# A change to a kernel

A Trainium2 kernel in raw Bass for eight cores. Each change is traced through the code before it is run; then its result is given, and at the end why.

## The inputs

From the reference program:

~~~python
kernel_name = 'mk_prb_d1_jaxref_4096_321ca8'
def setup_inputs(seed: int = 0):
    np.random.seed(seed)
    _w = jnp.asarray
    def _L0_attn_setup():
        import jax, jax.numpy as jnp
        import numpy as np
        H = 4096
        NH = 32
        QR = 1536
        KVR = 512
        RD = 64
        ND = 128
        VD = 128
        QK = RD + ND
        EPS = 1e-06
        THETA = 10000.0
        B, S = (2, 1024)
        def rmsnorm(x, w):
            norm = jnp.sqrt(jnp.sum(x * x, axis=-1, keepdims=True)) * x.shape[-1] ** (-0.5)
            return x / (norm + EPS) * w
        def rope_cos_sin(seq_len):
            inv_freq = 1.0 / THETA ** (jnp.arange(0, RD, 2, dtype=jnp.float32) / RD)
            t = jnp.arange(seq_len, dtype=jnp.float32)
            freqs = jnp.outer(t, inv_freq)
            emb = jnp.concatenate([freqs, freqs], -1)
            return (jnp.cos(emb), jnpp_cos_sin_dummy() if False else jnp.sin(emb))
        def rotate_half(x):
            x1, x2 = jnp.split(x, 2, axis=-1)
            return jnp.concatenate([-x2, x1], axis=-1)
        key = jax.random.key(seed)
        ks = jax.random.split(key, 8)
        sc = 0.02
        return {'hidden_states': jax.random.normal(ks[0], (B, S, H), jnp.float32), 'w_qa': jax.random.normal(ks[1], (H, QR), jnp.float32) * sc, 'g_qa': jnp.ones((QR,), jnp.float32), 'w_qb': jax.random.normal(ks[2], (QR, NH * QK), jnp.float32) * sc, 'w_kva': jax.random.normal(ks[3], (H, KVR + RD), jnp.float32) * sc, 'g_kva': jnp.ones((KVR,), jnp.float32), 'w_kvb': jax.random.normal(ks[4], (KVR, NH * (ND + VD)), jnp.float32) * sc, 'w_o': jax.random.normal(ks[5], (NH * VD, H), jnp.float32) * sc}
    _L0_attn_in = _L0_attn_setup()
    def _L0_ffn_setup():
        import jax, jax.numpy as jnp
        import numpy as np
        OUT, IN, RANK = (4096, 4096, 1024)
        B, T = (4, 4096)
        key = jax.random.key(seed)
        kx, ku, ks, kv = jax.random.split(key, 4)
        x = jax.random.normal(kx, (B, T, IN), dtype=jnp.float32)
        U = jax.random.normal(ku, (OUT, RANK), dtype=jnp.float32) / np.sqrt(OUT)
        S = jax.random.uniform(ks, (RANK,), dtype=jnp.float32, minval=0.1, maxval=10.0)
        S = jnp.sort(S)[::-1]
        V = jax.random.normal(kv, (IN, RANK), dtype=jnp.float32) / np.sqrt(IN)
        return {'x': x, 'U': U, 'S': S, 'V': V}
    _L0_ffn_in = _L0_ffn_setup()
    _d = {
        "L0_attn_hidden_states": _L0_attn_in["hidden_states"],
        "L0_attn_w_qa": _L0_attn_in["w_qa"],
        "L0_attn_g_qa": _L0_attn_in["g_qa"],
        "L0_attn_w_qb": _L0_attn_in["w_qb"],
        "L0_attn_w_kva": _L0_attn_in["w_kva"],
        "L0_attn_g_kva": _L0_attn_in["g_kva"],
        "L0_attn_w_kvb": _L0_attn_in["w_kvb"],
        "L0_attn_w_o": _L0_attn_in["w_o"],
        "L0_ffn_U": _L0_ffn_in["U"],
        "L0_ffn_S": _L0_ffn_in["S"],
        "L0_ffn_V": _L0_ffn_in["V"],
    }
    _x0 = _d["L0_attn_hidden_states"]
    _d["L0_attn_hidden_states"] = jax.random.normal(jax.random.fold_in(jax.random.key(seed), 1), (2, 4096, 4096), dtype=_x0.dtype)
    del _x0
    return _d
~~~

## The kernel

This version passes the check below. Parts that the changes do not touch are left out, as marked.

~~~python
import itertools
import math
import numpy as np
from contextlib import ExitStack
import concourse.bass as bass
import concourse.mybir as mybir
from concourse.bass_utils import run_bass_kernel_spmd
F32 = mybir.dt.float32
BF16 = mybir.dt.bfloat16
AF = mybir.ActivationFunctionType
ALU = mybir.AluOpType
AX = mybir.AxisListType
class Cfg:
    def __init__(self, D=4096, QR=1536, KVR=512, NH=32, RANK=1024,
# ... lines 15 to 20 left out
        self.QRC = QR // 128
# ... lines 22 to 33 left out
        self.SCALE = self.QK ** (-0.5)
        assert T_own % 512 == 0 and T_batch % 256 == 0
FULL = Cfg()
# ... lines 37 to 52 stand in the diff
        return 2 * p - 1 if k else 2 * p
    return p if name == "V" and k >= 4 else p + 1
def side_unit(p, i):
    for s in sorted(START):
        name, k = START[s]
        if s <= i < s + steps_of(name):
            who = owner(p, s)
            if 0 <= who < (2 * NPAIR if name == "l" else NPAIR):
                return name, who, 0 if name == "l" else k, i - s
    return None
def ends(p, i):
# ... lines 64 to 83 stand in the diff
        "kv_mm", "cs_mm", "ncs_done", "z_done", "mean_done", "sq_done", "add_done", "fold_done", "zsq_done",
        "zs_mm", "xs_mm", "rot_mm", "msq_done", "var_done", "chain", "d_done", "kc_done",
        "rcos_done", "rsin_done", "rsum_done", "kr_done", "krd_done",
        "qv_mm", "red_done", "csq_mm", "ncq_done", "q_ev", "qsq_done", "zq_mm", "qchain",
# ... lines 88 to 96 stand in the diff
    nc = bass.Bass("TRN2", target_bir_lowering=False)
    C = cfg
    def din(name, shape):
        return nc.dram_tensor(name, list(shape), F32, kind="ExternalInput").ap()
    NT, NO, DC, NH, KS = C.TSB, C.TSO, C.DC, C.NH, C.KS
    TO, TB = C.T_own, C.T_batch
    QRC, KVC, RC, NQC = C.QRC, C.KVC, C.RC, C.NQC
# ... lines 104 to 110 stand in the diff
    xo_in = din("xo", (TO, C.D))
    wkva_in = din("wkva", (128, DC * 640))
    wqv_in = din("wqv", (NW, 128, DC * 128))
    gs_in = din("gs", (128, QRC + KVC + RC))
    tab_in = din("tab", (NKN, 64, 1024))
    own_tab_in = din("own_tab", (128, 2 * TO))
    perm2_in = din("perm2d", (128, 128))
    wq_in = din("wq", (NPAIR, 128, QRC * 384))
# ... lines 119 to 124 left out
    with ExitStack() as top:
        E = top.enter_context
        S = {n: E(nc.semaphore(n)) for n in SEMS}
        BASE = 16512
        def at(off, name, cols, dt, parts=128):
            return nc.alloc_sbuf_tensor_at(name, [parts, cols], dt, offset=BASE + off)
        class Area:
            def __init__(self, off):
                self.off = off
            def put(self, name, cols, dt):
                t = at(self.off, name, cols, dt)
                self.off += -(-cols * (4 if dt is F32 else 2) // 32) * 32
                return t
# ... lines 138 to 140 left out
        ones_bf = a.put("ones_bf", 128, BF16)
# ... lines 142 to 152 left out
        A_MB, A_LV, A_T, A_COS, A_X, A_W = 83456, 87552, 91648, 100864, 104960, 170496
# ... lines 154 to 158 left out
        sin2 = at(A_COS + 2 * TO, "sin2", TO, BF16)
# ... lines 160 to 183 left out
        zs_ps = p1.enter_context(nc.psum_tensor("zsps", [128, 512], F32))
        xs_ps = p1.enter_context(nc.psum_tensor("xsps", [128, 512], F32))
# ... lines 186 to 195 left out
        qnope = [a.put(f"qnope{i}", 2048, BF16) for i in range(2)]
        qr = [a.put(f"qr{i}", 1024, BF16) for i in range(2)]
        qraw = a.put("qraw", 1024, BF16)
        qcos = a.put("qcos", 1024, BF16)
        qsin = a.put("qsin", 1024, BF16)
        sqt = [a.put(f"sqt{i}", 1024, BF16) for i in range(2)]
        qsq2 = a.put("qsq2", 1024, BF16)
        kfold = a.put("kfold", 1024, BF16)
        qfold = a.put("qfold", 1024, BF16)
        rfold = a.put("rfold", 512, BF16)
        A_TAIL = a.off
        PT = [a.put(f"PT{i}", 1024, BF16) for i in range(4)]
        acc = a.put("acc", 1024, F32)
        hl = a.put("hl", 2048, BF16)
        avraw = a.put("avraw", 1024, F32)
# ... lines 211 to 217 stand in the diff
        gbias = [gbuf[:, 10:11], gbuf[:, 11:12]]
        p3 = ExitStack()
        s_ps = p3.enter_context(nc.psum_tensor("sps", [128, 2048], F32))
        av_ps = p3.enter_context(nc.psum_tensor("avps", [128, 1024], F32))
# ... lines 222 to 226 left out
        assert A_X + 65536 + 8192 <= A_TAIL
# ... lines 228 to 230 left out
        out_ps = [p4.enter_context(nc.psum_tensor(f"outps{i}", [128, 512], F32)) for i in range(4)]
# ... lines 232 to 240 left out
            e.wait_ge(S[f"w_in{tile_slot(m)}"], 16 * ((m - 2) // 4 + 1 if m >= 2 else 1))
        def unit_bank(u):
            if u < HEAD and u % 3:
# ... lines 244 to 254 stand in the diff
            return max(4 * u, 2) if u < HEAD else 4 * u + 2
        def key_slot(p, g):
            return (NKN * p + g) % KSLOTS * 1024
        def unit_home(name, who, k):
            if name == "K":
                s = key_slot(who, k)
                return kring[:, s:s + 512], kring[:, s + 512:s + 1024]
            if name == "V":
                return vring[:, k * 1024:k * 1024 + 512], vring[:, k * 1024 + 512:(k + 1) * 1024]
            if name == "n":
                t = qnope[who % 2]
                return t[:, k * 512:k * 512 + 512], t[:, 1024 + k * 512:1536 + k * 512]
            return qraw[:, 0:512], qraw[:, 512:1024]
        def pool_program(e):
# ... lines 269 to 290 left out
            for m in range(NW):
                if 2 <= m < 6:
                    e.wait_ge(S["kv_mm"], 5 * NKN)
# ... lines 294 to 300 left out
            def load_wq(p):
                if p >= 1:
                    e.wait_ge(S["sd_mm"], all_of(UNIT["n", p - 1, 1]))
                e.dma_start(out=wq[:], in_=wq_in[p]).then_inc(S["wq_in"], 16)
            def load_wk(p):
                if p >= 1:
                    e.wait_ge(S["sd_mm"], all_of(UNIT["K", p - 1, NKN - 1]))
                e.dma_start(out=wk[:], in_=wk_in[p]).then_inc(S["wk_in"], 16)
            def load_wv(p):
                if p >= 1:
                    e.wait_ge(S["sd_mm"], all_of(UNIT["V", p - 1, NKN - 1]))
# ... lines 312 to 376 left out
        def vector_program(e):
# ... lines 378 to 490 left out
            def column_sums(m):
# ... lines 492 to 494 left out
                e.tensor_reduce(red[m % 2][:], ring[tile_slot(m)][:].rearrange("p (c m) -> p m c", c=DC),
                                axis=AX.X, op=ALU.add).then_inc(S["red_done"], 1)
# ... lines 497 to 508 left out
            for n in range(2 * QRC):
                if n == 4:
                    e.wait_ge(S["krs_mm"], 1)
                    e.reduce_max(krm, rot_ps[:], axis=AX.X).then_inc(S["krm_done"], 1)
# ... lines 513 to 522 left out
            for hf in range(2):
                e.wait_ge(S["qchain"], 4 * hf + 2)
                e.scalar_tensor_tensor(rqB[hf][:], vtmp[:] if hf else tA[:], C.EPS_RMS, rqB[hf][:],
                                       ALU.mult, ALU.add).then_inc(S["qd_done"], 1)
            for n in range(2 * QRC, 2 * NW):
# ... lines 528 to 530 left out
                if n == 2 * QRC:
                    e.wait_ge(S["zq_mm"], 2 * QRC)
# ... lines 533 to 536 left out
                e.scalar_tensor_tensor(vtmp[:], mB[hf][:], ncq[:, m:m + 1], kvt[n % 4],
                                       ALU.mult, ALU.add).then_inc(S["vt_done"], 1)
                e.wait_ge(S["vt_done"], n + 1 - 2 * QRC)
                lo = (m - QRC) * TO + hf * 512
                e.scalar_tensor_tensor(h1sT[:, lo:lo + 512], vtmp[:], Sv[:, m - QRC:m - QRC + 1],
                                       lnv[hf][:], ALU.mult, ALU.mult).then_inc(S["q_ev"], 1)
                if hf == 0 and m + 1 < NW:
                    column_sums(m + 1)
                if n == 2 * QRC:
                    e.wait_ge(S["qchain"], 8)
                k = 3 * (n - 2 * QRC)
                for i in range(k, min(k + 3, 2 * QRC)):
# ... lines 549 to 589 stand in the diff
                    e.wait_ge(S["km_done"], (NKN - 1) * p + g - 1)
                e.tensor_tensor(kfold[:], kfold[:], sqt[g % 2][:], ALU.max
                                ).then_inc(S["km_done"], 1)
            def normalize(n):
                e.wait_ge(S["r_done"], n + 1)
# ... lines 595 to 597 left out
                if n >= 2 and not last:
                    e.wait_ge(S[f"o_out{n % 2}"], 16 * (n // 2))
# ... lines 600 to 619 stand in the diff
                e.scalar_tensor_tensor(gmax, gprod[:, 0:1], 1e-18, gprod[:, 1:2], ALU.max, ALU.max
# ... lines 621 to 627 stand in the diff
                if J % 32 == 0:
                    return
                e.wait_ge(S["exp_done"], J + 1)
                done = next(sums)
                if J % 32 > 1:
                    e.wait_ge(S["acc_done"], done)
                elif J > 32:
                    e.wait_ge(S["hl_done"], J // 32 * 2)
                e.tensor_tensor(acc[:], PT[(J - 1) % 4][:] if J % 32 == 1 else acc[:], PT[J % 4][:],
                                ALU.add).then_inc(S["acc_done"], 1)
            def split_sums(n):
                e.wait_ge(S["acc_done"], 31 * (n + 1))
                if n >= 1:
                    e.wait_ge(S["sd_mm"], all_of(UNIT["l", n - 1, 0]))
                e.tensor_copy(hl[:, 0:1024], acc[:]).then_inc(S["hl_done"], 1)
                e.wait_ge(S["hl_done"], 2 * n + 1)
                e.tensor_tensor(hl[:, 1024:2048], acc[:], hl[:, 0:1024], ALU.subtract
                                ).then_inc(S["hl_done"], 1)
            def evict_values(n):
                e.wait_ge(S["av_mm"], 64 * (n + 1))
                if n >= 1:
# ... lines 649 to 669 stand in the diff
                for i in range(ITS):
# ... lines 671 to 710 stand in the diff
                e.wait_ge(S[f"xres_in{n % 4}"], 16 * (n // 4 + 1))
                if n >= 4:
                    e.wait_ge(S[f"out_q{n % 4}"], 16 * (n // 4))
                e.tensor_tensor(stage[n % 4][:], out_ps[n % 4][:], xres[n % 4][:], ALU.add
                                ).then_inc(S["out_ev"], 1)
        def scalar_program(e):
            e.wait_ge(S["memset_done"], len(const_vals) + 2)
            def squares(s, k):
# ... lines 719 to 721 left out
                elif s >= 1:
# ... lines 723 to 738 left out
            def chain_first(s):
                c = 7 * s
                e.wait_ge(S["var_done"], s + 1)
                e.activation(lnv[s % 2][:], tA[:], AF.Ln, bias=C.EPS_LN).then_inc(S["chain"], 1)
# ... lines 743 to 751 left out
            def chain_second(s):
# ... lines 753 to 755 left out
                e.activation(tB[:], tB[:], AF.Ln).then_inc(S["chain"], 1)
# ... lines 757 to 795 left out
            for n in range(2 * QRC):
# ... lines 797 to 801 left out
                else:
                    e.wait_ge(S["add_done"], 15 * NKN)
# ... lines 804 to 807 left out
            for hf in range(2):
                e.wait_ge(S["zq_mm"], 2 * QRC)
                if hf == 0:
                    e.wait_ge(S["kr_done"], NKN)
                e.activation(rqB[hf][:], (zs_ps, xs_ps)[hf][:], AF.Ln, scale=1.0 / C.QR, bias=1e-18
# ... lines 813 to 820 left out
                e.activation(rqB[hf][:], rqB[hf][:], AF.Ln).then_inc(S["qchain"], 1)
                e.wait_ge(S["qchain"], 4 * hf + 3)
                e.activation(rqB[hf][:], rqB[hf][:], AF.Exp, scale=-1.0).then_inc(S["qchain"], 1)
            for m in range(QRC + 1, NW):
# ... lines 825 to 836 stand in the diff
            def guard_root(p):
                e.wait_ge(S["gmax_done"], p + 1)
                e.activation(gln, gmax, AF.Ln).then_inc(S["gln_done"], 1)
                e.wait_ge(S["gln_done"], p + 1)
                e.activation(gexp, gln, AF.Exp, scale=0.5, bias=math.log(1.01 * C.SCALE)
                             ).then_inc(S["gexp_done"], 1)
            def evict_values(n):
                e.wait_ge(S["av_mm"], 64 * (n + 1))
                if n >= 1:
                    e.wait_ge(S["o_done"], n)
                e.activation(avraw[:, 0:512], av_ps[:, 0:512], AF.Identity
                             ).then_inc(S["avx_ev"], 1)
# ... lines 849 to 861 stand in the diff
                    e.wait_ge(S["km_done"], (NKN - 1) * p)
                elif g >= 3:
                    e.wait_ge(S["km_done"], (NKN - 1) * p + g - 2)
# ... lines 865 to 874 stand in the diff
            for p in range(NPAIR):
# ... lines 876 to 895 stand in the diff
                        e.wait_ge(S["gb_done"], p + 1)
                    if I >= 4:
                        J = I - 4
                        e.wait_ge(S["av_mm"], 2 * (J + 1))
                        e.wait_ge(S["acc_done"], 31 * (J // 32) + max(J % 32, 1))
# ... lines 901 to 906 stand in the diff
            e.wait_ge(S["memset_done"], len(const_vals) + 2)
            for c in range(DC):
# ... lines 909 to 911 left out
                for i in (4, 0, 1, 2, 3):
                    w = w_kva[:, c * 640 + i * 128:c * 640 + i * 128 + 128]
                    m1 = e.matmul(xs_ps[:, i:i + 1], w, ones_bf[:, 0:1], start=(c == 0 and i == 4),
                                  stop=(c == DC - 1), skip_group_check=True)
                    mm = e.matmul(kvt[i], w, xb[0][:, c * 512:(c + 1) * 512], start=(c == 0),
                                  stop=(c == DC - 1))
                    if c == DC - 1:
                        mm.then_inc(S["kv_mm"], 1)
            m1.then_inc(S["cs_mm"], 1)
            def token_sums(s):
# ... lines 922 to 924 left out
                for i in range(KVC):
                    mm = e.matmul(zs_ps[:], ones_bf[:], zsqt[:, i * 512:(i + 1) * 512],
                                  start=(i == 0), stop=(i == KVC - 1))
                mm.then_inc(S["zs_mm"], 1)
# ... lines 929 to 941 left out
            for s in range(1, NKN):
                for i in (4, 0, 1, 2, 3):
# ... lines 944 to 946 left out
                    for c in range(DC):
                        if i == 4 and c % 8 == 0:
                            wait_x(e, s, c)
                        mm = e.matmul(kvt[i], w_kva[:, c * 640 + i * 128:c * 640 + i * 128 + 128],
                                      xb[s % 2][:, c * 512:(c + 1) * 512], start=(c == 0),
                                      stop=(c == DC - 1))
                    mm.then_inc(S["kv_mm"], 1)
                    if i == 4:
                        token_sums(s - 1)
            def query_sums(n):
                e.wait_ge(S["qsq_done"], n + 1)
                if n < 2:
                    e.wait_ge(S["chain" if n == 0 else "var_done"], 7 * NKN if n == 0 else NKN)
                e.matmul((zs_ps, xs_ps)[n % 2][:], ones_bf[:], qsqt[n % 4][:], start=(n < 2),
                         stop=(n >= 2 * QRC - 2), skip_group_check=True).then_inc(S["zq_mm"], 1)
            for n in range(2 * NW):
# ... lines 963 to 969 left out
                for c in range(DC):
                    mm = e.matmul(kvt[n % 4], ring[tile_slot(m)][:, c * 128:(c + 1) * 128],
# ... lines 972 to 974 left out
                if hf == 1:
# ... lines 976 to 981 left out
                    e.matmul(kvt[4][:, m:m + 1], red[m % 2][:], ones_f32[:, 0:1], start=True, stop=True,
                             skip_group_check=True).then_inc(S["csq_mm"], 1)
# ... lines 984 to 987 left out
                if n == 3:
                    e.wait_ge(S["krx_done"], NKN - 1)
                    e.wait_ge(S["rsin_done"], NKN)
                    e.matmul(rot_ps[:], ones_bf[64:128, :], rt[0][64:128, :], start=True, stop=True
                             ).then_inc(S["krs_mm"], 1)
            def rows(to0, to1, w0, x0, w1, x1, start, stop):
                m0 = e.matmul(to0, w0[0:64, :], x0[0:64, :], start=start, stop=stop,
                              skip_group_check=True)
                m1 = e.matmul(to1, w1[64:128, :], x1[64:128, :], start=start, stop=stop,
                              skip_group_check=True)
                return m0, m1
            def open_unit(u, depth):
                if u >= depth:
                    wait_unit_empty(e, u - depth)
            def close_part(u, part, mm):
                mm[0].then_inc(S["sd_mm"], 1)
                mm[1].then_inc(S["sd_mm"], 1)
            def swap_wait(u):
                e.wait_ge(S["sd_mm"], half_of(u))
            def key_part(p, g, part):
                u = UNIT["K", p, g]
                bank = unit_bank(u)
                X, Y = (bank[:, 0:512], bank[:, 512:1024])[::1 - 2 * part]
                if part:
                    swap_wait(u)
# ... lines 1013 to 1016 left out
                for c in range(KVC):
                    w = [wk[:, c * 256 + h * 128:c * 256 + h * 128 + 128] for h in range(2)]
                    tok = k_cnT[:, c * TB + g * 512:c * TB + g * 512 + 512]
                    mm = rows(X, Y, w[part], tok, w[1 - part], tok, c == 0 and not part,
                              c == KVC - 1 and part == 1)
                close_part(u, part, mm)
            def value_part(p, g, part):
                u = UNIT["V", p, g]
                bank = unit_bank(u)
                X, Y = (bank[:, 0:512], bank[:, 512:1024])[::1 - 2 * part]
                if part:
                    swap_wait(u)
                else:
                    open_unit(u, 3 if u < HEAD else 1)
                    if g == 0:
                        e.wait_ge(S["wv_in"], 16 * (p + 1))
                for t in range(2):
                    for c in range(KVC):
# ... lines 1035 to 1037 left out
                        mm = rows(X[:, t * 256:(t + 1) * 256], Y[:, t * 256:(t + 1) * 256],
                                  tok[part], w, tok[1 - part], w, t == 0 and c == 0 and not part,
                                  t == 1 and c == KVC - 1 and part == 1)
                close_part(u, part, mm)
# ... lines 1042 to 1062 stand in the diff
                bank = unit_bank(u)
                X, Y = (bank[:, 0:512], bank[:, 512:1024])[::1 - 2 * part]
                if part:
                    swap_wait(u)
                else:
                    open_unit(u, 3 if u < HEAD else 1)
                    wait_unit_empty(e, UNIT["rope", p, 0])
                tok = [qraw[:, b * 512:b * 512 + 512] for b in range(2)]
                close_part(u, part, rows(X, Y, perm2, tok[part], perm2, tok[1 - part],
                                         not part, part == 1))
            def sums_part(n, part):
                u = UNIT["l", n, 0]
                bank = unit_bank(u)
                X, Y = (bank[:, 0:512], bank[:, 512:1024])[::1 - 2 * part]
                if part:
                    swap_wait(u)
                else:
                    open_unit(u, 1)
                    e.wait_ge(S["hl_done"], 2 * n + 2)
                for k in range(2):
                    r = [hl[:, k * 1024 + h * 512:k * 1024 + h * 512 + 512] for h in range(2)]
# ... lines 1084 to 1116 stand in the diff
                    wait_unit_empty(e, HEAD - 2)
                    wait_unit_empty(e, HEAD - 1)
                    e.wait_ge(S["krd_done"], NKN)
                if I >= 2:
                    e.wait_ge(S["exp_done"], I - 1)
                half = i // 32
# ... lines 1123 to 1125 left out
                q = [qnope[p % 2][:, half * 1024 + h * 512:half * 1024 + h * 512 + 512] for h in range(2)]
                rk_ = kr2[:, kt * 128:(kt + 1) * 128]
                rq_ = qr[p % 2][:, half * 512:half * 512 + 512]
                rows(b[:, 0:512], b[:, 512:1024], k[0], q[0], k[1], q[1], True, False)
                mm = rows(b[:, 0:512], b[:, 512:1024], rk_, rq_, rk_, rq_, False, False)
                mm[0].then_inc(S["sc_first"], 1)
                mm[1].then_inc(S["sc_first"], 1)
            def scores_second(I):
                p, i, kt = I // ITS, I % ITS, I % 32
                half = i // 32
# ... lines 1136 to 1140 left out
                mm = rows(b[:, 512:1024], b[:, 0:512], k[1], q[1], k[0], q[0], False, True)
                mm[0].then_inc(S["s_mm"], 1)
                mm[1].then_inc(S["s_mm"], 1)
            def values_first(J):
                p, kt = J // ITS, J % 32
                if p == NPAIR - 1 and J % ITS < 32 and kt % 4 == 0 and kt >= 16:
                    wait_unit_empty(e, UNIT["V", p, kt // 4])
# ... lines 1148 to 1158 left out
                mm = rows(av_ps[:, 0:512], av_ps[:, 512:1024], v[0], r[0], v[1], r[1],
                          kt == 0, False)
                mm[0].then_inc(S["a1_done"], 1)
                mm[1].then_inc(S["a1_done"], 1)
            def values_second(J):
# ... lines 1164 to 1167 left out
                mm = rows(av_ps[:, 512:1024], av_ps[:, 0:512], v[1], r[1], v[0], r[0],
                          False, kt == 31)
                mm[0].then_inc(S["av_mm"], 1)
                mm[1].then_inc(S["av_mm"], 1)
            def side_part(name, who, k, part):
                if name == "K":
                    key_part(who, k, part)
                elif name == "V":
                    value_part(who, k, part)
                elif name == "perm":
# ... lines 1178 to 1189 stand in the diff
                if unit and unit[0] in ("rope", "n"):
                    query_piece(*unit)
                elif unit:
                    side_part(*unit)
            e.wait_ge(S["qnorm_done"], 2 * QRC)
            e.wait_ge(S["qchain"], 8)
            e.wait_ge(S["krm_done"], 1)
            for n, (name, k) in enumerate(HEAD_START):
                if n == 1:
                    e.wait_ge(S["q_ev"], 2 * NW - 2)
                elif n == 2:
# ... lines 1201 to 1220 left out
            def head_products(n, lo, hi):
                j, t = n // NO, n % NO
                for c in range(lo, hi):
                    mm = e.matmul(out_ps[n % 4][:], oT[t // 4][:, c * 512 + t % 4 * 128:
                                                               c * 512 + t % 4 * 128 + 128],
                                  wo[j % 2][:, c * 512:(c + 1) * 512], start=False, stop=(c == NH - 1))
                if hi == NH:
                    mm.then_inc(S["out_mm"], 1)
# ... lines 1229 to 1268 left out
def make_perm():
    perm = np.zeros((64, 64), dtype=np.float32)
# ... lines 1271 to 1277 left out
def make_in_map(cfg, weights, x_full, r):
# ... lines 1279 to 1282 left out
    NB, TO = cfg.T_batch // 512, cfg.T_own
# ... lines 1284 to 1293 left out
def kernel(L0_attn_hidden_states, L0_attn_w_qa, L0_attn_g_qa, L0_attn_w_qb,
# ... lines 1295 to 1300 left out
    qb = np.concatenate([qb[..., 0, :128], qb[..., 1, :128], qb[..., 0, 128:], qb[..., 1, 128:]],
                        axis=-1).transpose(2, 1, 0, 3)
# ... lines 1303 to 1333 left out
~~~

## The check

Each version is built for the chip and then run in the instruction-level simulator with its race detector on. The run must end, and the outputs must be finite and agree with the reference within bounds. A version can fail by a data race, a semaphore race, a deadlock, NaN or inf, wrong values, a read of memory that it has not written, or a refusal by the build. The simulator fills memory that was never written with NaN and refuses most reads of bytes that still belong to an earlier tile.

## Change 1, to the kernel above

~~~diff
--- before.py
+++ after.py
@@ -37,16 +37,15 @@
 NPAIR = 16
 ITS = 64
 SEQ = (2, 3, 4, 5, 6, 7, 0, 1)
-START = {0: ("rope", 0), 6: ("l", 1), 8: ("perm", 0), 10: ("V", 4), 12: ("V", 5), 14: ("K", 0),
+START = {0: ("rope", 0), 6: ("l", 1), 8: ("V", 4), 10: ("perm", 0), 12: ("V", 5), 14: ("K", 0),
          16: ("V", 6), 18: ("K", 1), 20: ("V", 7), 22: ("K", 2), 24: ("K", 3), 26: ("n", 0),
-         32: ("n", 1), 38: ("l", 0), 40: ("K", 4), 42: ("V", 0), 44: ("K", 5), 46: ("V", 1),
-         48: ("K", 6), 50: ("K", 7), 52: ("V", 2), 54: ("gq", 0), 56: ("gk", 0), 58: ("V", 3)}
-WIDE = ("perm", "l", "gq", "gk")
+         34: ("n", 1), 42: ("l", 0), 44: ("V", 0), 46: ("K", 4), 48: ("V", 1), 50: ("K", 5),
+         52: ("V", 2), 54: ("K", 6), 56: ("K", 7), 58: ("V", 3), 60: ("g", 0)}
 HEAD_START = (("rope", 0), ("n", 0), ("n", 1), ("perm", 0), ("K", 0), ("V", 0), ("K", 1), ("V", 1),
-              ("K", 2), ("K", 3), ("K", 4), ("K", 5), ("K", 6), ("K", 7), ("gq", 0), ("V", 2),
-              ("gk", 0), ("V", 3))
+              ("K", 2), ("K", 3), ("K", 4), ("K", 5), ("K", 6), ("K", 7), ("V", 2), ("g", 0), ("V", 3))
+STEPS = {"rope": 6, "n": 8}
 def steps_of(name):
-    return 6 if name in ("rope", "n") else 2
+    return STEPS.get(name, 2)
 def owner(p, s):
     name, k = START[s]
     if name == "l":
@@ -64,20 +63,14 @@
     unit = side_unit(p, i) if i >= 0 else None
     return unit[:3] if unit and unit[3] == steps_of(unit[0]) - 1 else None
 def unit_table():
-    number, narrow, wide = {}, [], []
-    def add(name, who, k):
-        number[name, who, k] = len(narrow)
-        narrow.append((narrow[-1] if narrow else 0) + (name not in WIDE))
-        wide.append((wide[-1] if wide else 0) + (name in WIDE))
-    for name, k in HEAD_START:
-        add(name, 0, k)
+    order = [(name, 0, k) for name, k in HEAD_START]
     for p in range(NPAIR):
         for i in range(ITS):
             unit = side_unit(p, i)
             if unit and unit[3] == 0:
-                add(*unit[:3])
-    add("l", 2 * NPAIR - 1, 0)
-    return number, narrow, wide
+                order.append(unit[:3])
+    order.append(("l", 2 * NPAIR - 1, 0))
+    return {unit: n for n, unit in enumerate(order)}
 SEMS = ("memset_done", "const_in", "perm_in", "gs_in", "tab_in",
         *(f"x0_in{k}" for k in range(8)), *(f"wa_in{k}" for k in range(8)),
         *(f"x_in{b}_{k}" for b in range(2) for k in range(4)), *(f"w_in{k}" for k in range(6)),
@@ -88,9 +81,9 @@
         "qd_done", "rstd_done", "qnorm_done", "vt_done",
         "wq_in", "wk_in", "wv_in", "krq_done", "krx_done", "krs_mm", "krm_done",
         "sc_first", "s_mm", "exp_done", "a1_done", "av_mm", "avx_ev", "avy_ev", "acc_done",
-        "hl_done", "sd_mm", "x_free", "y_free", "w_free", "qc_done", "qrot_done", "pq_done",
+        "hl_done", "sd_mm", "x_free", "y_free", "qf_done", "kf_done", "rf_done", "rq_done", "qc_done", "qrot_done", "pq_done",
         "pk_done", "km_done", "qm_done", "rm_done", "ps_done", "gprod_done", "gmax_done",
-        "gln_done", "gexp_done", "gb_done", "r_done", "ln_done", "o_done", "o_out0", "o_out1",
+        "gln_done", "gexp_done", "gb_done", "r_done", "ln_done", "qs_done", "o_done", "o_out0", "o_out1",
         "wo_in0", "wo_in1", "u_in0", "u_in1", "oT0_in", "oT1_in", "xres_in0", "xres_in1",
         "xres_in2", "xres_in3", "out_mm", "out_ev", "out_q0", "out_q1", "out_q2", "out_q3")
 def build_program(cfg: Cfg):
@@ -104,7 +97,7 @@
     NKN = TB // 512
     KVR, RD = C.KVR, C.RD
     NSTEP = NPAIR * ITS
-    UNIT, NARROW, WIDES = unit_table()
+    UNIT = unit_table()
     HEAD = len(HEAD_START)
     NW = QRC + RC
     xt_in = din("xt", (NKN, 128, DC * 512))
@@ -211,7 +204,10 @@
         recip = a.put("recip", 1024, F32)
         oTt = [a.put(f"oTt{i}", 1024, BF16) for i in range(2)]
         gbuf = a.put("gbuf", 16, F32)
-        assert a.off <= 212832
+        qf = a.put("qf", 512, BF16)
+        kf = a.put("kf", 512, BF16)
+        gqs = a.put("gqs", 512, F32)
+        assert a.off <= 212832, a.off
         rq, rk, gprod = gbuf[:, 0:2], gbuf[:, 2:4], gbuf[:, 4:6]
         gmax, gln, gexp = (gbuf[:, n:n + 1] for n in (6, 7, 8))
         krm = ncs[:, 5:6]
@@ -244,11 +240,8 @@
                 return s_ps[:, (u % 3 - 1) * 1024:(u % 3) * 1024]
             return sd_ps[:]
         def wait_unit_empty(e, u):
-            if u and WIDES[u] > WIDES[u - 1]:
-                e.wait_ge(S["w_free"], WIDES[u])
-            else:
-                e.wait_ge(S["x_free"], NARROW[u])
-                e.wait_ge(S["y_free"], NARROW[u])
+            e.wait_ge(S["x_free"], u + 1)
+            e.wait_ge(S["y_free"], u + 1)
         def all_of(u):
             return 4 * u + 6 if u < HEAD - 1 else 4 * u + 4
         def half_of(u):
@@ -549,41 +542,75 @@
                     query_norm(i)
             def evict_second(name, who, k):
                 u = UNIT[name, who, k]
+                bank = unit_bank(u)[:, 512:1024]
                 e.wait_ge(S["sd_mm"], all_of(u))
-                e.tensor_copy(unit_home(name, who, k)[1], unit_bank(u)[:, 512:1024]
-                              ).then_inc(S["y_free"], 1)
+                if name == "l":
+                    if who >= 1:
+                        e.wait_ge(S["o_done"], who)
+                    e.tensor_copy(recip[:, 512:1024], bank).then_inc(S["y_free"], 1)
+                elif name == "perm":
+                    if who == 0:
+                        e.wait_ge(S["const_in"], 32)
+                    else:
+                        e.wait_ge(S["qrot_done"], who)
+                    e.tensor_tensor(qsin[:, 512:1024], bank, sin2[:, 512:1024], ALU.mult
+                                    ).then_inc(S["y_free"], 1)
+                elif name == "g":
+                    e.reduce_max(rk, bank.rearrange("p (h n) -> p h n", h=2), axis=AX.X
+                                 ).then_inc(S["y_free"], 1)
+                else:
+                    e.tensor_copy(unit_home(name, who, k)[1], bank).then_inc(S["y_free"], 1)
             def query_cos(p):
                 wait_unit_empty(e, UNIT["rope", p, 0])
                 if p == 0:
                     e.wait_ge(S["const_in"], 32)
                 e.tensor_tensor(qcos[:], qraw[:], cos2[:], ALU.mult).then_inc(S["qc_done"], 1)
             def query_rotate(p):
-                u = UNIT["perm", p, 0]
-                e.wait_ge(S["sd_mm"], all_of(u))
-                e.tensor_tensor(qsin[:], unit_bank(u), sin2[:], ALU.mult
-                                ).then_inc(S["w_free"], 1)
+                wait_unit_empty(e, UNIT["perm", p, 0])
+                e.tensor_tensor(qsin[:, 0:512], qsin[:, 0:512], sin2[:, 0:512], ALU.mult
+                                ).then_inc(S["qs_done"], 1)
                 e.wait_ge(S["qc_done"], p + 1)
-                e.wait_ge(S["w_free"], WIDES[u])
+                e.wait_ge(S["qs_done"], p + 1)
                 e.tensor_tensor(qr[p % 2][:], qcos[:], qsin[:], ALU.add
                                 ).then_inc(S["qrot_done"], 1)
             def rope_max(p):
                 e.wait_ge(S["ps_done"], p + 1)
                 if p >= 1:
-                    e.wait_ge(S["sd_mm"], all_of(UNIT["gq", p - 1, 0]))
+                    e.wait_ge(S["sd_mm"], all_of(UNIT["g", p - 1, 0]))
                 e.tensor_tensor(rfold[:], qsq2[:, 0:512], qsq2[:, 512:1024], ALU.max
                                 ).then_inc(S["rm_done"], 1)
-            def query_max(p):
-                t = qnope[p % 2]
-                wait_unit_empty(e, UNIT["n", p, 1])
+                e.wait_ge(S["rm_done"], p + 1)
+                e.tensor_tensor(rfold[:, 0:256], rfold[:, 0:256], rfold[:, 256:512], ALU.max
+                                ).then_inc(S["rf_done"], 1)
+            def query_squares(p, h):
+                wait_unit_empty(e, UNIT["n", p, h])
+                if h:
+                    e.wait_ge(S["qm_done"], 2 * p + 1)
+                else:
+                    e.wait_ge(S["rm_done"], p + 1)
+                t = qnope[p % 2][:].rearrange("q (b h n) -> q b h n", b=2, h=2)[:, :, h, :]
+                e.tensor_tensor(qsq2[:].rearrange("q (b n) -> q b n", b=2), t, t, ALU.mult
+                                ).then_inc(S["pq_done"], 1)
+            def query_max(p, h):
+                e.wait_ge(S["pq_done"], 2 * p + h + 1)
+                if p >= 1 and h == 0:
+                    e.wait_ge(S["qf_done"], p)
+                e.tensor_tensor(qfold[:, h * 512:h * 512 + 512], qsq2[:, 0:512], qsq2[:, 512:1024],
+                                ALU.max).then_inc(S["qm_done"], 1)
+            def halves(t, b):
+                return t[:].rearrange("q (h b n) -> q h b n", h=2, b=2)[:, :, b, :]
+            def query_fold(p):
+                e.wait_ge(S["qm_done"], 2 * p + 2)
                 if p >= 1:
-                    e.wait_ge(S["sd_mm"], all_of(UNIT["gq", p - 1, 0]))
-                e.wait_ge(S["rm_done"], p + 1)
-                e.tensor_tensor(qfold[:], t[:, 0:1024], t[:, 0:1024], ALU.mult
-                                ).then_inc(S["pq_done"], 1)
-                e.tensor_tensor(qsq2[:], t[:, 1024:2048], t[:, 1024:2048], ALU.mult
-                                ).then_inc(S["pq_done"], 1)
-                e.wait_ge(S["pq_done"], 2 * (p + 1))
-                e.tensor_tensor(qfold[:], qfold[:], qsq2[:], ALU.max).then_inc(S["qm_done"], 1)
+                    e.wait_ge(S["sd_mm"], all_of(UNIT["g", p - 1, 0]))
+                e.tensor_tensor(qf[:].rearrange("q (h n) -> q h n", h=2), halves(qfold, 0),
+                                halves(qfold, 1), ALU.max).then_inc(S["qf_done"], 1)
+            def key_fold(p):
+                e.wait_ge(S["km_done"], (NKN - 1) * (p + 1))
+                if p >= 1:
+                    e.wait_ge(S["sd_mm"], all_of(UNIT["g", p - 1, 0]))
+                e.tensor_tensor(kf[:].rearrange("q (h n) -> q h n", h=2), halves(kfold, 0),
+                                halves(kfold, 1), ALU.max).then_inc(S["kf_done"], 1)
             def key_max(p, g):
                 e.wait_ge(S["pk_done"], NKN * p + g + 1)
                 if g > 1:
@@ -600,20 +627,12 @@
                 to = oT[n % 2][:, (NPAIR - 1) * 1024:] if last else oTt[n % 2][:]
                 e.tensor_tensor(to, avraw[:], recip[:], ALU.mult
                                 ).then_inc(S["o_done"], 1)
-            def longest(name, p, to):
-                u = UNIT[name, p, 0]
-                e.wait_ge(S["sd_mm"], all_of(u))
-                e.reduce_max(to, unit_bank(u).rearrange("p (h n) -> p h n", h=2), axis=AX.X
-                             ).then_inc(S["w_free"], 1)
-            def evict_sums(n):
-                u = UNIT["l", n, 0]
-                e.wait_ge(S["sd_mm"], all_of(u))
-                if n >= 1:
-                    e.wait_ge(S["o_done"], n)
-                e.tensor_copy(recip[:], unit_bank(u)).then_inc(S["w_free"], 1)
             def guard_product(p):
+                wait_unit_empty(e, UNIT["g", p, 0])
+                e.reduce_max(rq, gqs[:].rearrange("p (h n) -> p h n", h=2), axis=AX.X
+                             ).then_inc(S["rq_done"], 1)
                 e.wait_ge(S["krm_done"], 1)
-                e.wait_ge(S["w_free"], WIDES[UNIT["gk", p, 0]])
+                e.wait_ge(S["rq_done"], p + 1)
                 e.scalar_tensor_tensor(gprod, rk, krm, rq, ALU.add, ALU.mult
                                        ).then_inc(S["gprod_done"], 1)
                 e.wait_ge(S["gprod_done"], p + 1)
@@ -621,7 +640,7 @@
                                        ).then_inc(S["gmax_done"], 1)
             def guard_bias(p):
                 e.wait_ge(S["gexp_done"], p + 1)
-                e.tensor_scalar(gbias[p % 2], gexp, -1.0, 30.0, ALU.mult, ALU.add
+                e.tensor_scalar(gbias[p % 2], gexp, -1.0, 60.0, ALU.mult, ALU.add
                                 ).then_inc(S["gb_done"], 1)
             sums = itertools.count(0)
             def add_step(J):
@@ -649,21 +668,22 @@
                     e.wait_ge(S["o_done"], n)
                 e.tensor_copy(avraw[:, 512:1024], av_ps[:, 512:1024]).then_inc(S["avy_ev"], 1)
             for name, k in HEAD_START:
-                if name not in WIDE:
-                    evict_second(name, 0, k)
-                    if name == "rope":
-                        query_cos(0)
-                    elif name == "K" and k:
-                        key_max(0, k)
-                    elif name == "V" and k == 1:
-                        rope_max(0)
-                        query_max(0)
+                evict_second(name, 0, k)
+                if name == "rope":
+                    query_cos(0)
                 elif name == "perm":
                     query_rotate(0)
-                elif name == "gq":
-                    longest("gq", 0, rq)
-                elif name == "gk":
-                    longest("gk", 0, rk)
+                elif name == "K" and k:
+                    key_max(0, k)
+                elif name == "V" and k == 1:
+                    rope_max(0)
+                    for h in range(2):
+                        query_squares(0, h)
+                        query_max(0, h)
+                    query_fold(0)
+                elif name == "V" and k == 2:
+                    key_fold(0)
+                elif name == "g":
                     guard_product(0)
             guard_bias(0)
             for p in range(NPAIR):
@@ -671,40 +691,41 @@
                     I = p * ITS + i
                     if I >= 2:
                         add_step(I - 2)
+                    if i == 0 and p >= 1:
+                        guard_bias(p)
                     if I % 32 == 2 and I >= 32:
                         evict_values(I // 32 - 1)
                         split_sums(I // 32 - 1)
                     done = ends(p, i)
-                    if done and done[0] not in WIDE:
+                    if done:
                         evict_second(*done)
                         if done[0] == "rope":
                             query_cos(p + 1)
-                    elif done and done[0] == "l":
-                        evict_sums(done[1])
-                    elif done and done[0] == "perm":
-                        query_rotate(p + 1)
-                    elif done and done[0] == "gq":
-                        longest("gq", p + 1, rq)
-                    elif done and done[0] == "gk":
-                        longest("gk", p + 1, rk)
-                        guard_product(p + 1)
                     if p + 1 < NPAIR:
-                        if i == 15:
+                        if i == 12:
+                            query_rotate(p + 1)
+                        elif i == 16:
                             rope_max(p + 1)
-                        elif i == 39:
-                            query_max(p + 1)
-                        elif i == 61:
-                            guard_bias(p + 1)
+                        elif i in (37, 44):
+                            query_squares(p + 1, i // 44)
+                        elif i in (39, 46):
+                            query_max(p + 1, i // 46)
+                        elif i == 50:
+                            query_fold(p + 1)
+                        elif i == 62:
+                            guard_product(p + 1)
                     before = ends(p, i - 2)
                     if before and before[0] == "K" and before[2]:
                         key_max(p + 1, before[2])
-                    if i == 14 and p >= 1 or i == 46:
+                        if before[2] == NKN - 1:
+                            key_fold(p + 1)
+                    if i == 14 and p >= 1 or i == 48:
                         normalize(2 * p - 1 if i == 14 else 2 * p)
             add_step(NSTEP - 2)
             add_step(NSTEP - 1)
             evict_values(2 * NPAIR - 1)
             split_sums(2 * NPAIR - 1)
-            evict_sums(2 * NPAIR - 1)
+            evict_second("l", 2 * NPAIR - 1, 0)
             normalize(2 * NPAIR - 1)
             for n in range(C.NJ * NO):
                 e.wait_ge(S["out_mm"], n + 1)
@@ -825,12 +846,26 @@
                 column_sums(m)
             def evict_first(name, who, k):
                 u = UNIT[name, who, k]
+                bank = unit_bank(u)[:, 0:512]
                 e.wait_ge(S["sd_mm"], all_of(u))
-                e.activation(unit_home(name, who, k)[0], unit_bank(u)[:, 0:512], AF.Identity
-                             ).then_inc(S["x_free"], 1)
+                if name == "l":
+                    if who >= 1:
+                        e.wait_ge(S["o_done"], who)
+                    e.activation(recip[:, 0:512], bank, AF.Ln).then_inc(S["x_free"], 1)
+                elif name == "perm":
+                    if who >= 1:
+                        e.wait_ge(S["qrot_done"], who)
+                    e.activation(qsin[:, 0:512], bank, AF.Identity).then_inc(S["x_free"], 1)
+                elif name == "g":
+                    if who >= 1:
+                        e.wait_ge(S["rq_done"], who)
+                    e.activation(gqs[:], bank, AF.Identity).then_inc(S["x_free"], 1)
+                else:
+                    e.activation(unit_home(name, who, k)[0], bank, AF.Identity
+                                 ).then_inc(S["x_free"], 1)
             def log_sums(n):
-                e.wait_ge(S["w_free"], WIDES[UNIT["l", n, 0]])
-                e.activation(recip[:], recip[:], AF.Ln).then_inc(S["ln_done"], 1)
+                wait_unit_empty(e, UNIT["l", n, 0])
+                e.activation(recip[:, 512:1024], recip[:, 512:1024], AF.Ln).then_inc(S["ln_done"], 1)
             def reciprocal_sums(n):
                 e.wait_ge(S["ln_done"], n + 1)
                 e.activation(recip[:], recip[:], AF.Exp, scale=-1.0).then_inc(S["r_done"], 1)
@@ -849,13 +884,13 @@
             def rope_squares(p):
                 e.wait_ge(S["qrot_done"], p + 1)
                 if p >= 1:
-                    e.wait_ge(S["qm_done"], p)
+                    e.wait_ge(S["qm_done"], 2 * p)
                 e.activation(qsq2[:], qr[p % 2][:], AF.Square).then_inc(S["ps_done"], 1)
             def key_squares(p, g):
                 s = key_slot(p, g)
                 wait_unit_empty(e, UNIT["K", p, g])
                 if g == 0 and p >= 1:
-                    e.wait_ge(S["sd_mm"], all_of(UNIT["gk", p - 1, 0]))
+                    e.wait_ge(S["kf_done"], p)
                 elif g == 0:
                     e.wait_ge(S["krm_done"], 1)
                 elif g < 3 and p >= 1:
@@ -865,10 +900,9 @@
                 e.activation((sqt[g % 2] if g else kfold)[:], kring[:, s:s + 1024], AF.Square
                              ).then_inc(S["pk_done"], 1)
             for name, k in HEAD_START:
-                if name not in WIDE:
-                    evict_first(name, 0, k)
-                    if name == "K":
-                        key_squares(0, k)
+                evict_first(name, 0, k)
+                if name == "K":
+                    key_squares(0, k)
                 elif name == "perm":
                     rope_squares(0)
             guard_root(0)
@@ -876,20 +910,20 @@
                 for i in range(ITS):
                     I = p * ITS + i
                     done = ends(p, i)
-                    if done and done[0] not in WIDE:
+                    if done:
                         evict_first(*done)
                     before = ends(p, i - 1)
                     if before and before[0] == "K":
                         key_squares(p + 1, before[2])
                     if I % 32 == 2 and I >= 32:
                         evict_values(I // 32 - 1)
-                    if i == 10 and p >= 1 or i == 40:
-                        log_sums(2 * p - 1 if i == 10 else 2 * p)
-                    elif i == 12 and p >= 1 or i == 44:
-                        reciprocal_sums(2 * p - 1 if i == 12 else 2 * p)
+                    if i == 8 and p >= 1 or i == 44:
+                        log_sums(2 * p - 1 if i == 8 else 2 * p)
+                    elif i == 10 and p >= 1 or i == 46:
+                        reciprocal_sums(2 * p - 1 if i == 10 else 2 * p)
                     elif i == 14 and p + 1 < NPAIR:
                         rope_squares(p + 1)
-                    elif i == 60 and p + 1 < NPAIR:
+                    elif i == 63 and p + 1 < NPAIR:
                         guard_root(p + 1)
                     e.wait_ge(S["s_mm"], 2 * (I + 1))
                     if i == 0:
@@ -901,6 +935,7 @@
                     e.activation(PT[I % 4][:], s_ps[:, I % 2 * 1024:(I % 2 + 1) * 1024], AF.Exp,
                                  scale=C.SCALE, bias=gbias[p % 2]).then_inc(S["exp_done"], 1)
             evict_values(2 * NPAIR - 1)
+            evict_first("l", 2 * NPAIR - 1, 0)
             log_sums(2 * NPAIR - 1)
             reciprocal_sums(2 * NPAIR - 1)
         def tensor_program(e):
@@ -1042,21 +1077,23 @@
             def query_piece(name, p, h, piece):
                 u = UNIT[name, p, h]
                 bank = unit_bank(u)
-                part = piece // 3
+                half = steps_of(name) // 2
+                part = piece // half
                 X, Y = (bank[:, 0:512], bank[:, 512:1024])[::1 - 2 * part]
                 if piece == 0:
                     open_unit(u, 3 if u < HEAD else 1)
                     if name == "rope":
                         e.wait_ge(S["wq_in"], 16 * (p + 1))
-                elif piece == 3:
+                elif piece == half:
                     swap_wait(u)
-                for c in range(piece % 3 * 4, piece % 3 * 4 + 4):
+                per = QRC // half
+                for c in range(piece % half * per, piece % half * per + per):
                     lo = c * 384 + (256 if name == "rope" else h * 128)
                     w = wq[:, lo:lo + 128]
                     tok = [q_cnT[:, c * TO + b * 512:c * TO + b * 512 + 512] for b in range(2)]
                     mm = rows(X, Y, w, tok[part], w, tok[1 - part], c == 0 and not part,
                               c == QRC - 1 and part == 1)
-                if piece % 3 == 2:
+                if piece % half == half - 1:
                     close_part(u, part, mm)
             def perm_part(p, part):
                 u = UNIT["perm", p, 0]
@@ -1084,33 +1121,24 @@
                     mm = rows(X, Y, ones_bf, r[part], ones_bf, r[1 - part], k == 0 and not part,
                               k == 1 and part == 1)
                 close_part(u, part, mm)
-            def guard_query_part(p, part):
-                u = UNIT["gq", p, 0]
+            def guard_part(p, part):
+                u = UNIT["g", p, 0]
                 bank = unit_bank(u)
-                X, Y = (bank[:, 0:512], bank[:, 512:1024])[::1 - 2 * part]
-                r = [qfold[:, h * 512:h * 512 + 512] for h in range(2)]
+                X, Y = bank[:, 0:512], bank[:, 512:1024]
                 if part:
                     swap_wait(u)
-                    mm = rows(X, Y, ones_bf, r[1], ones_bf, r[0], False, True)
+                    m0, m1 = rows(Y, X, ones_bf, kf, ones_bf, qf, False, False)
+                    m1 = e.matmul(X[:, 256:512], ones_bf[64:128, :], rfold[64:128, 0:256], start=False,
+                                  stop=True, skip_group_check=True)
                 else:
                     open_unit(u, 3 if u < HEAD else 1)
-                    e.wait_ge(S["qm_done"], p + 1)
-                    e.wait_ge(S["rm_done"], p + 1)
-                    rows(X, Y, ones_bf, r[0], ones_bf, r[1], True, False)
-                    mm = rows(X, Y, ones_bf, rfold, ones_bf, rfold, False, False)
-                close_part(u, part, mm)
-            def guard_key_part(p, part):
-                u = UNIT["gk", p, 0]
-                bank = unit_bank(u)
-                X, Y = (bank[:, 0:512], bank[:, 512:1024])[::1 - 2 * part]
-                r = [kfold[:, h * 512:h * 512 + 512] for h in range(2)]
-                if part:
-                    swap_wait(u)
-                else:
-                    open_unit(u, 3 if u < HEAD else 1)
-                    e.wait_ge(S["km_done"], (NKN - 1) * (p + 1))
-                close_part(u, part, rows(X, Y, ones_bf, r[part], ones_bf, r[1 - part],
-                                         not part, part == 1))
+                    e.wait_ge(S["qf_done"], p + 1)
+                    e.wait_ge(S["rf_done"], p + 1)
+                    e.wait_ge(S["kf_done"], p + 1)
+                    m0, m1 = rows(X, Y, ones_bf, qf, ones_bf, kf, True, False)
+                    m0 = e.matmul(X[:, 0:256], ones_bf[0:64, :], rfold[0:64, 0:256], start=False,
+                                  stop=False, skip_group_check=True)
+                close_part(u, part, (m0, m1))
             def scores_first(I):
                 p, i, kt = I // ITS, I % ITS, I % 32
                 if I == 0:
@@ -1178,12 +1206,11 @@
                     perm_part(who, part)
                 elif name == "l":
                     sums_part(who, part)
-                elif name == "gq":
-                    guard_query_part(who, part)
-                elif name == "gk":
-                    guard_key_part(who, part)
-                else:
-                    for piece in range(3 * part, 3 * part + 3):
+                elif name == "g":
+                    guard_part(who, part)
+                else:
+                    half = steps_of(name) // 2
+                    for piece in range(half * part, half * part + half):
                         query_piece(name, who, k, piece)
             def side(p, i):
                 unit = side_unit(p, i)
~~~

### Trace

1. The hunks, in order.
 - START/HEAD_START: units are re-timed, "gq"/"gk" merge into "g", "n" takes 8 steps, and the head shrinks from 18 to 17 units.
 - `unit_table`: one number per unit; WIDE/NARROW go away.
 - SEMS: adds `qf_done`, `kf_done`, `rf_done`, `rq_done`, `qs_done`.
 - Buffers: new `qf`, `kf` (512 bf16 each) and `gqs` (512 fp32).
 - `wait_unit_empty`: now `x_free` and `y_free` at u+1.
 - Vector: `evict_second` handles "l", "perm" and "g"; query squares and maxima go per head; adds `query_fold` and `key_fold`; `guard_product` reduces `gqs`; bias 30 becomes 60.
 - Vector and scalar head loops and step loops are re-timed; scalar `evict_first` handles the same new names.
 - Tensor: `query_piece` uses half = steps/2; `guard_part` replaces the two guard parts.

2. Step table. Starts are 0 rope (6 steps), 6 l, 8 V4, 10 perm, 12 V5, 14 K0, up to 24 K3, then 26 n0 (8), 34 n1 (8), 42 l, 44 V0, through 58 V3 and 60 g to 61. No overlap appears. For "n", half = 4 and `per = QRC // half` = 3, so 4×3 = 12 chunks per part. For "rope", 3×4 = 12. Both cover QRC = 12.

3. Space. The additions are 1024 + 1024 + 2048 = 4096 bytes, against the assertion at 212832. The allocations at printed lines 186 to 195 are left out, so the total cannot be formed.

4. Eviction counters. Each unit gives one `x_free` on scalar and one `y_free` on vector, in unit order, so u+1 means units 0..u are empty. For I = 0, `wait_unit_empty(e, HEAD - 1)` asks for 17 of each, which covers unit 14 in s_ps[1024:2048] and unit 16 in s_ps[0:1024]. X and Y are different 2 KiB banks, so the scalar and vector reads do not share a bank.

5. Guard matmuls. Part 0 writes X with `qf[0:64]` and then `rfold[0:64, 0:256]`, both from rows 0 to 63, and Y with `kf[64:128]`. Part 1 writes Y from `kf[0:64]` and X from `qf[64:128]` and `rfold[64:128, 0:256]`. Could two row tiles meet in one bank? `swap_wait(u)` lies between the parts, so no. Y's last matmul has stop=False; the Trainium skill's PSUM page states that `last_mm` has no observable effect.

6. Folding. `query_squares(p, h)` takes both token halves of head h from `qnope`; `query_max` fills `qfold[h*512...]`; `query_fold` compresses each head to 256 columns. The shapes [128, 2, 256] agree. `qsq2` reuse is covered by `rm_done` p+1 for h = 0, `qm_done` 2p+1 for h = 1, and `qm_done` 2p in `rope_squares`.

7. `qsin` and `recip`. Scalar writes `qsin[:, 0:512]` after `qrot_done` who, and `query_rotate` waits for the perm unit to empty and for `qs_done`. Scalar writes Ln into `recip[:, 0:512]` after `o_done` who; `log_sums` waits for both halves. At steps 43/44/46/48 and 7/8/10/14 each consumer follows its producer.

8. Steady guard. K7 ends at step 57, scalar squares it at 58, and vector runs `key_max` and `key_fold` at 59. The tensor engine's `guard_part` waits on `kf_done` at step 60. The vector's step 59 needs V3's parts at 58 and 59, scalar's squares of K7 at 58 and exps already issued, so this closes: V3 is evicted with `all_of(u)` = 4u+4 there, a count that includes no later unit.

9. The head uses a different count. `return 4 * u + 6 if u < HEAD - 1 else 4 * u + 4`. `close_part` gives two increments per part, four per unit. For u = 0 the wait is 6, which is unit 0's four plus the first two of unit 1. With `max(4 * u, 2)` in `half_of`, the order is part 0 of u+1 before part 1 of u: totals 2, 4, 6, 8, 10. So evicting any head unit except the last needs part 0 of the next unit closed.

10. Numbering the new head: rope 0, n0 1, n1 2, perm 3, K0 4, V0 5, K1 6, V1 7, K2 8, K3 9, K4 10, K5 11, K6 12, K7 13, V2 14, g 15, V3 16. HEAD = 17, so units below 16 take 4u+6.

11. Does `kf_done` reach the tensor engine in time? `guard_part` part 0 for g (unit 15) has `e.wait_ge(S["kf_done"], p + 1)`, that is 1, before any of its matmuls or increments. The only increment is in `key_fold`, and the vector head loop calls it under `elif name == "V" and k == 2`, after `evict_second(name, 0, k)` for that same unit 14.

12. That eviction runs `e.wait_ge(S["sd_mm"], all_of(u))` with u = 14, that is 62. Units 0 to 14 complete give 15 × 4 = 60. The missing two must come from unit 15, whose first part is parked on `kf_done`. Vector holds `key_fold(0)` behind the wait for 62, and the tensor queue holds g's increments behind `kf_done` 1.

13. Could another path break the loop? Part of the tensor head loop is left out, but it would have to close V3 (unit 16) before g to reach 62. That contradicts `half_of(15)` = 60. If part 1 of V2 is issued after part 0 of g, as the counts say, `sd_mm` stops at 58. In either order it never reaches 62. Scalar's `evict_first("V", 0, 2)` also waits for 62 and stops.

14. Why the old placement was free of this: `guard_key_part` waited on `km_done`, which K7 (unit 13) produced after a wait for 58, while gk was unit 16. The needed look-ahead was part 0 of unit 14 only. The new producer sits at the unit immediately before its consumer.

15. Weighing. The cycle of steps 11 and 12 is met in the head on every schedule, before the step loop and before any output. The bias of 60 and the unformed space total are lesser doubts; the build assertion cannot be shown to fire. The forecast is a hang with the vector engine at `sd_mm` 62 and the tensor engine at `kf_done` 1.

Verdict before the run: it deadlocks (chance of passing: 4 in 100).

### Result

The version deadlocked.

~~~text
DeadlockException: Deadlock detected!
simulate(): machine quiescent with 5 timeline(s) still parked — deadlock:
  Core 0: PE waits for DVE, DVE waits for PE.
  Core 0: PE is stuck at I-17026 (EventSemaphore, just before kernel.py:1029): kf_done (Sem189) is 0 and must be >= 1. DVE I-1718 (TensorTensor, kernel.py:612) would add 1, but comes 3 instructions after I-1715, where DVE is stuck; 15 more instructions would add to it.
  Core 0: DVE is stuck at I-1715 (EventSemaphore, just before kernel.py:562): sd_mm (Sem185) is 58 and must be >= 62. PE I-17028 (Matmult, kernel.py:1031) would add 1, but comes 2 instructions after I-17026, where PE is stuck; 1413 more instructions would add to it.
  Core 0: SP is stuck at I-142 (EventSemaphore, just before kernel.py:347): o_done (Sem208) is 0 and must be >= 1. DVE I-1942 (TensorTensor, kernel.py:628) would add 1, but comes 227 instructions after I-1715, where DVE is stuck; 31 more instructions would add to it.
  Core 0: ACT is stuck at I-7831 (EventSemaphore, just before kernel.py:864): sd_mm (Sem185) is 58 and must be >= 62. PE I-17028 (Matmult, kernel.py:1031) would add 1, but comes 2 instructions after I-17026, where PE is stuck; 1413 more instructions would add to it.
  Core 0: PL is stuck at I-554 (EventSemaphore, just before kernel.py:305): sd_mm (Sem185) is 58 and must be >= 100. PE I-17028 (Matmult, kernel.py:1031) would add 1, but comes 2 instructions after I-17026, where PE is stuck; 1413 more instructions would add to it.
~~~

## Trying a fix

Steps 10 to 12 found it: DVE stands at `sd_mm` 62 with 58 reached, PE at `kf_done` 1, since `key_fold(0)` follows V2's eviction. ACT needs the same 62. A repair must fold after `key_max(0, 7)`, when K7's eviction has needed only 58.

~~~diff
--- before.py
+++ after.py
@@ -676,4 +676,6 @@
                 elif name == "K" and k:
                     key_max(0, k)
+                    if k == NKN - 1:
+                        key_fold(0)
                 elif name == "V" and k == 1:
                     rope_max(0)
@@ -682,6 +684,4 @@
                         query_max(0, h)
                     query_fold(0)
-                elif name == "V" and k == 2:
-                    key_fold(0)
                 elif name == "g":
                     guard_product(0)
~~~

Unit 13's eviction needs 58, the count already reached, so `kf_done` rises before V2's eviction and g's part 0 can supply 62. `kfold` is complete at `km_done` 7, and the steady loop already folds directly after K7's maximum. The build passed the space assertion. Remaining risks are faults hidden behind the hang: the bias of 60 enlarges the sums given to Ln, Y's group ends with stop=False, and left-out lines of the tensor head loop may depend on unit positions. Chance of passing: 84 in 100.

The patched version passed the check.

The run ends and its outputs agree, so the patch cures the cycle. One count in the try is off: g's part 0 brings `sd_mm` only from 58 to 60, and V2's part 1, which the tensor queue issues after it, brings the 62. It only moves `key_fold(0)` ahead of V2's eviction in the vector queue and adds no wait. No part of the change is given up, and the step loop already folds after K7. The bias of 60 and the stop=False on Y passed in this run; the patched version was not run on a chip.

## Why change 1 failed

In the head, `all_of(u)` is `4 * u + 6` for every unit but the last, so an eviction also needs the first part of the next unit. An operand of that next unit's first part must therefore not be made behind this eviction. Before the change "gq" and "V" 2 stood between K7 and "gk", and the last `km_done` came straight after K7.

The waits are real instructions in the program, and the Trainium skill's hang page lists an unsatisfiable set of semaphore waits as a cause of hangs, so a chip would hang too; not run.

The trace in hindsight. Steps 9 to 12 decided it: the look-ahead in `all_of`, the numbering, and `kf_done` behind an eviction that needs g's own first part.

Step 8 speaks of the step loop, whose units are numbered from 17, so its count of 4u+4 for V3 holds and includes no later unit. Step 14 holds too.

The results settle the lesser doubts of step 15 as far as the check goes: the build succeeded, so the space total fits, and the patched version passed with the bias of 60 in place. Step 13 leaned on left-out head lines; the message confirms its count at the stop.

To carry over. When a unit order with look-ahead waits is changed, or a producer is moved in it, compute for each consumer which unit's eviction must come before its operand, and check that this eviction's count needs nothing that the consumer's queue issues after its wait for the operand.
